# A change to a kernel

A Trainium2 kernel in Tile for eight cores. Each change is traced through the code before it is run; then its result is given, and at the end why.

## The inputs

From the reference program:

~~~python
kernel_name = 'mk_adj_preln_d2_adj_r2_3afb1b'
~~~

The reference program's inputs, by name, type and shape, before any split over the cores:

~~~text
x: bfloat16 [32, 256, 128]
adj: bfloat16 [32, 256, 256]
L0_gnn_w_se: bfloat16 [3, 128]
L0_gnn_b_se: bfloat16 [3]
L0_gnn_conv1_w: bfloat16 [128, 128, 1]
L0_gnn_bn1_g: bfloat16 [128]
L0_gnn_bn1_b: bfloat16 [128]
L0_gnn_bn1_m: bfloat16 [128]
L0_gnn_bn1_v: bfloat16 [128]
L0_gnn_conv2_w: bfloat16 [128, 128, 17]
L0_gnn_bn2_g: bfloat16 [128]
L0_gnn_bn2_b: bfloat16 [128]
L0_gnn_bn2_m: bfloat16 [128]
L0_gnn_bn2_v: bfloat16 [128]
L0_gnn_w_msg: bfloat16 [128, 128]
L0_gnn_b_msg: bfloat16 [128]
L0_gnn_w_ih: bfloat16 [384, 256]
L0_gnn_b_ih: bfloat16 [384]
L0_gnn_w_hh: bfloat16 [384, 128]
L0_gnn_b_hh: bfloat16 [384]
L1_gnn_W_a: bfloat16 [128, 128]
L1_gnn_bias: bfloat16 [1, 128]
~~~

## The kernel

This version passes the check below.

~~~python
import concourse.bass as bass
import concourse.tile as tile
from concourse import mybir
F32 = mybir.dt.float32
BF = mybir.dt.bfloat16
ALU = mybir.AluOpType
ACTF = mybir.ActivationFunctionType
ROWS = ("core_a", "core_b", "hbm")
G = 4
NEG = -9000000000000000.0 * 2.5
NP = 5
SPLIT = (3,)
ORDER = [
    4, 30, 5, 6, 0, 29, 27, 8, 7, 28, 32, 1, 2, 12, 33, 9, 10, 34, 11, 13, 35, 56, 17, 54, 14, 55, 36, 58, 3,
    15, 57, 37, 20, 60, 59, 16, 61, 31, 62, 43, 18, 38, 21, 22, 46, 63, 39, 23, 47, 48, 49, 24, 40, 25, 50,
    41, 65, 42, 26, 67, 64, 19, 111, 51, 66, 68, 69, 75, 268, 70, 71, 72, 133, 134, 44, 76, 77, 241, 78, 79,
    45, 80, 81, 52, 90, 405, 83, 84, 85, 82, 86, 53, 143, 245, 240, 73, 239, 87, 88, 91, 92, 244, 93, 460, 94,
    74, 135, 136, 243, 125, 238, 126, 127, 112, 515, 113, 114, 115, 242, 89, 128, 570, 102, 103, 104, 105,
    144, 246, 145, 107, 146, 106, 247, 147, 116, 108, 148, 149, 109, 150, 110, 151, 95, 152, 117, 118, 119,
    153, 248, 154, 155, 251, 156, 157, 250, 158, 249, 159, 160, 161, 162, 163, 164, 120, 165, 166, 121, 167,
    168, 252, 253, 254, 255, 122, 256, 130, 131, 123, 96, 184, 132, 185, 97, 186, 269, 169, 100, 98, 300, 187,
    101, 290, 99, 291, 137, 292, 170, 124, 171, 172, 173, 174, 257, 129, 180, 181, 182, 188, 258, 410, 293,
    189, 190, 175, 176, 177, 183, 178, 301, 191, 138, 139, 193, 179, 140, 141, 192, 270, 271, 142, 302, 303,
    216, 304, 201, 272, 215, 194, 273, 195, 199, 200, 217, 224, 196, 197, 198, 222, 223, 205, 282, 283, 305,
    306, 202, 307, 207, 308, 206, 309, 259, 260, 203, 261, 262, 284, 285, 218, 219, 208, 220, 264, 204, 263,
    221, 265, 337, 209, 310, 266, 311, 267, 312, 346, 313, 210, 314, 225, 274, 275, 276, 211, 277, 315, 228,
    316, 278, 317, 212, 213, 318, 226, 319, 287, 214, 288, 230, 279, 229, 280, 384, 289, 227, 231, 320, 386,
    321, 383, 281, 322, 294, 323, 324, 232, 325, 385, 326, 286, 327, 328, 387, 329, 233, 330, 331, 388, 234,
    332, 333, 334, 335, 235, 236, 295, 336, 390, 296, 297, 237, 298, 389, 360, 520, 439, 299, 465, 438, 391,
    392, 338, 441, 361, 369, 440, 393, 575, 339, 442, 340, 398, 344, 443, 345, 347, 394, 362, 363, 395, 364,
    399, 348, 341, 342, 370, 343, 444, 367, 445, 349, 350, 368, 371, 365, 366, 354, 446, 447, 352, 351, 372,
    373, 448, 396, 397, 355, 377, 400, 353, 449, 401, 453, 451, 356, 450, 452, 454, 375, 402, 374, 357, 358,
    378, 403, 376, 359, 379, 455, 404, 456, 493, 380, 494, 381, 458, 495, 496, 382, 457, 497, 406, 498, 548,
    407, 549, 408, 550, 551, 459, 409, 499, 411, 500, 414, 552, 501, 412, 461, 502, 417, 553, 413, 415, 416,
    503, 462, 508, 463, 419, 506, 504, 509, 464, 507, 421, 418, 467, 555, 468, 505, 554, 466, 420, 469, 510,
    471, 470, 422, 511, 472, 423, 473, 424, 512, 425, 426, 474, 556, 557, 513, 427, 475, 558, 514, 428, 563,
    429, 430, 476, 431, 559, 561, 562, 432, 478, 479, 564, 560, 516, 480, 481, 433, 477, 565, 482, 566, 517,
    518, 434, 567, 519, 483, 484, 485, 435, 486, 568, 521, 487, 522, 523, 526, 525, 569, 436, 488, 524, 528,
    527, 437, 489, 571, 530, 490, 572, 529, 573, 533, 534, 491, 531, 574, 492, 576, 579, 577, 532, 535, 536,
    582, 578, 580, 581, 537, 584, 538, 539, 540, 583, 541, 586, 542, 585, 599, 598, 600, 543, 601, 588, 589,
    587, 544, 602, 603, 590, 545, 591, 604, 592, 546, 605, 593, 547, 606, 594, 607, 595, 608, 596, 597, 609,
]
def input_shard_spec():
    return {"x": (ROWS, None, None), "adj": (ROWS, None, None)}
class View:
    def __init__(self, base, chain):
        self.base, self.chain = base, chain
    def _then(self, name, *a, **k):
        return View(self.base, self.chain + ((name, a, k),))
    def __getitem__(self, key):
        return self._then("__getitem__", key)
    def rearrange(self, *a, **k):
        return self._then("rearrange", *a, **k)
    def unsqueeze(self, *a):
        return self._then("unsqueeze", *a)
    def to_broadcast(self, *a):
        return self._then("to_broadcast", *a)
    def get(self):
        v = self.base.get()
        for name, a, k in self.chain:
            v = getattr(v, name)(*a, **k)
        return v
class Ref(View):
    def __init__(self, kind, shape, dtype, name, make):
        self.kind, self.shape, self.dtype, self.name, self.make = kind, shape, dtype, name, make
        self.base, self.chain, self.value = self, (), None
    def get(self):
        if self.value is None:
            self.value = self.make(self)
        return self.value
class Engine:
    def __init__(self, rec, key):
        self.rec, self.key = rec, key
    def __getattr__(self, method):
        def record(*a, **k):
            self.rec.ops.append((self.key, method, a, k))
        return record
class Recorder:
    def __init__(self, make):
        self.make, self.ops, self.count = make, [], 0
        self.V, self.S, self.P, self.T, self.Q = (Engine(self, k) for k in ("vector", "scalar", "gpsimd", "tensor", "sync"))
    def _tile(self, kind, shape, dtype, name):
        self.count += 1
        return Ref(kind, shape, dtype, f"{name}_{self.count}", self.make)
    def sb(self, shape, dtype, name):
        return self._tile("sb", shape, dtype, name)
    def ps(self, shape, dtype, name):
        return self._tile("ps", shape, dtype, name)
    def send(self, piece, y):
        self.ops.append(("send", "send", (piece, y), {}))
def program(R, ins):
    V, S, P, T, Q = R.V, R.S, R.P, R.T, R.Q
    xs = R.sb([128, G, 2, 128], BF, name="xs")
    xv = ins["x"].rearrange("g (p b) d -> p g b d", b=2)
    adj = R.sb([128, G, 2, 256], BF, name="adj")
    av = ins["adj"].rearrange("g (p b) m -> p g b m", b=2)
    vecs = R.sb([9, 128], BF, name="vecs")
    vecb = R.sb([8, 128], BF, name="vecb")
    w2 = R.sb([128, 128, 17], BF, name="w2")
    c1w = R.sb([128, 128], BF, name="c1w")
    msgw = R.sb([128, 128], BF, name="msgw")
    wih = R.sb([128, 3, 256], BF, name="wih")
    whh = R.sb([128, 3, 128], BF, name="whh")
    wa = R.sb([128, 128], BF, name="wa")
    mbias = R.sb([128, 128], BF, name="mbias")
    biasb = R.sb([128, 128], BF, name="biasb")
    ident = R.sb([128, 128], BF, name="ident")
    ones = R.sb([128, 512], BF, name="ones")
    half = R.sb([128, 128], BF, name="half")
    nhalf = R.sb([128, 8], F32, name="nhalf")
    c1p = R.sb([128, G, 2, 136], BF, name="c1p")
    UW = R.sb([128, 2, 144], BF, name="UW")
    def L(n):
        return ins["L0_gnn_" + n]
    V.memset(ident[:], 1.0)
    V.memset(nhalf[:], -0.5)
    V.memset(mbias[:], 0.0)
    P.affine_select(out=ident[:], in_=ident[:], compare_op=ALU.is_equal, fill=0.0, base=0, pattern=[[-1, 128]], channel_multiplier=1)
    Q.dma_start(out=xs[:, 0:2], in_=xv[:, 0:2])
    S.dma_start(out=c1w[:], in_=L("conv1_w").rearrange("o i k -> o (i k)"))
    for i, (n, e) in enumerate((("bn1_g", Q), ("bn2_g", Q), ("bn1_v", S), ("bn2_v", S), ("bn1_m", Q), ("bn1_b", P))):
        e.dma_start(out=vecs[i : i + 1, :], in_=L(n)[None, :])
    P.dma_start(out=vecs[6:9, :], in_=L("w_se"))
    Q.dma_start(out=w2[:], in_=L("conv2_w"))
    Q.dma_start(out=xs[:, 2:4], in_=xv[:, 2:4])
    Q.dma_start(out=adj[:, 0:2], in_=av[:, 0:2])
    Q.dma_start(out=msgw[:], in_=L("w_msg"))
    P.dma_start(out=mbias[0:1, :], in_=L("b_msg")[None, :])
    P.dma_start(out=vecb[0:1, :], in_=L("bn2_m")[None, :])
    P.dma_start(out=vecb[1:2, :], in_=L("bn2_b")[None, :])
    P.dma_start(out=vecb[2:5, :], in_=L("b_ih").rearrange("(t d) -> t d", d=128))
    Q.dma_start(out=whh[:], in_=L("w_hh").rearrange("(t p) i -> p t i", p=128))
    Q.dma_start(out=wih[:], in_=L("w_ih").rearrange("(t p) i -> p t i", p=128))
    Q.dma_start(out=vecb[5:8, :], in_=L("b_hh").rearrange("(t d) -> t d", d=128))
    Q.dma_start(out=adj[:, 2:4], in_=av[:, 2:4])
    Q.dma_start(out=wa[:], in_=ins["L1_gnn_W_a"])
    Q.dma_start(out=biasb[:], in_=ins["L1_gnn_bias"].to_broadcast((128, 128)))
    V.memset(ones[:], 1.0)
    V.memset(UW[:], -1.0)
    V.memset(c1p[:, :, :, 0:4], 0.0)
    V.memset(c1p[:, :, :, 132:136], 0.0)
    S.activation(out=half[:], in_=ident[:], func=ACTF.Copy, scale=0.5)
    warm = R.ps([128, 512], F32, name="warm")
    for _ in range(11):
        T.matmul(warm[:], lhsT=ones[:, 0:128], rhs=ones[:], start=True, stop=True)
    vt = R.sb([128, 6], F32, name="vt")
    vb = R.sb([128, 8], F32, name="vb")
    gb = R.sb([128, 2], F32, name="gb")
    wseT = R.sb([128, 3], BF, name="wseT")
    sc = R.sb([128, 2], F32, name="sc")
    tmp2 = R.sb([128, 2], F32, name="tmp2")
    bb = R.sb([128, 2], F32, name="bb")
    wT1 = R.sb([128, 2, 128], BF, name="wT1")
    w2T = R.sb([128, 17, 128], BF, name="w2T")
    gT = R.sb([128, 3, 3, 128], BF, name="gT")
    def prep_small():
        wps = R.ps([128, 3, 128], BF, name="wps")
        T.transpose(wps[:, 0, :], c1w[:], ident[:])
        T.transpose(wps[:, 1, :], msgw[:], ident[:])
        S.copy(out=wT1[:], in_=wps[:, 0:2, :])
        wp2 = R.ps([128, 9], BF, name="wp2")
        T.transpose(wp2[:], vecs[:], ident[0:9, 0:9])
        V.tensor_copy(out=vt[:], in_=wp2[:, 0:6])
        V.tensor_copy(out=wseT[:], in_=wp2[:, 6:9])
        V.tensor_scalar(out=tmp2[:], in0=vt[:, 2:4], scalar1=1e-5, scalar2=None, op0=ALU.add)
        P.tensor_tensor(out=tmp2[:], in0=tmp2[:], in1=nhalf[:, 0:2], op=ALU.pow)
        V.tensor_tensor(out=sc[:], in0=vt[:, 0:2], in1=tmp2[:], op=ALU.mult)
        V.tensor_tensor(out=bb[:, 0:1], in0=vt[:, 4:5], in1=sc[:, 0:1], op=ALU.mult)
        V.tensor_tensor(out=bb[:, 0:1], in0=vt[:, 5:6], in1=bb[:, 0:1], op=ALU.subtract)
    def prep_late():
        wp3 = R.ps([128, 8], BF, name="wp3")
        T.transpose(wp3[:], vecb[:], ident[0:8, 0:8])
        V.tensor_copy(out=vb[:], in_=wp3[:])
        V.tensor_tensor(out=bb[:, 1:2], in0=vb[:, 0:1], in1=sc[:, 1:2], op=ALU.mult)
        V.tensor_tensor(out=bb[:, 1:2], in0=vb[:, 1:2], in1=bb[:, 1:2], op=ALU.subtract)
        V.tensor_tensor(out=gb[:], in0=vb[:, 2:4], in1=vb[:, 5:7], op=ALU.add)
        V.tensor_scalar(out=gb[:], in0=gb[:], scalar1=0.5, scalar2=None, op0=ALU.mult)
    def prep_w2():
        V.tensor_scalar(out=w2[:], in0=w2[:], scalar1=sc[:, 1:2], scalar2=None, op0=ALU.mult)
        for k0 in (0, 6, 12):
            n = min(6, 17 - k0)
            p2 = R.ps([128, 6, 128], BF, name="p2")
            for k in range(n):
                T.transpose(p2[:, k, :], w2[:, :, k0 + k], ident[:])
            S.copy(out=w2T[:, k0 : k0 + n, :], in_=p2[:, 0:n, :])
    def prep_gru():
        for s in (2, 1, 0):
            p2 = R.ps([128, 3, 128], BF, name="p2g")
            for t in range(3):
                src = whh[:, t, :] if s == 2 else wih[:, t, s * 128 : (s + 1) * 128]
                T.transpose(p2[:, t, :], src, ident[:])
            S.copy(out=gT[:, s], in_=p2[:])
    h0 = R.sb([128, G, 2, 128], BF, name="h0")
    hT = R.sb([128, G, 2, 128], BF, name="hT")
    xcT = R.sb([128, G, 2, 128], BF, name="xcT")
    nmT = R.sb([128, G, 2, 128], BF, name="nmT")
    msg = R.sb([128, G, 2, 128], BF, name="msg")
    x1 = R.sb([128, G, 2, 128], BF, name="x1")
    h2 = R.sb([128, G, 2, 128], BF, name="h2")
    h2b = R.sb([128, G, 2, 128], BF, name="h2b")
    mb = R.sb([128, G, 2, 256], BF, name="mb")
    UT = R.sb([64, 2, 2, 2, 128], BF, name="UT")
    y = [R.sb([128, 256], BF, name=f"y{q}") for q in range(4)]
    def layernorm(n, src, dst):
        st = R.sb([128, n, 6], F32, name="st")
        mv = R.sb([128, n, 2], F32, name="mv")
        rs = R.sb([128, n, 1], F32, name="rs")
        for i in range(n):
            V.bn_stats(out=st[:, i, :], in_=src(i))
        for i in range(n):
            V.bn_aggr(out=mv[:, i, :], in_=st[:, i, :])
        V.tensor_scalar(out=rs[:], in0=mv[:, :, 1:2], scalar1=1e-5, scalar2=None, op0=ALU.add)
        P.tensor_tensor(out=rs[:], in0=rs[:], in1=nhalf[:, 0:n].unsqueeze(2), op=ALU.pow)
        for i in range(n):
            V.tensor_scalar(out=dst(i), in0=src(i), scalar1=mv[:, i, 0:1], scalar2=rs[:, i, :], op0=ALU.subtract, op1=ALU.mult)
    def pair(q):
        g0 = 2 * q
        gs = slice(g0, g0 + 2)
        layernorm(4, lambda i: xs[:, g0 + i // 2, i % 2, :], lambda i: h0[:, g0 + i // 2, i % 2, :])
        hp = R.ps([128, 2, 2, 128], BF, name="hp")
        for g in range(2):
            for b in range(2):
                T.transpose(hp[:, g, b, :], h0[:, g0 + g, b, :], ident[:])
        V.tensor_scalar(out=hT[:, gs], in0=hp[:], scalar1=0.0, scalar2=None, op0=ALU.max)
        cp = R.ps([128, 2, 2, 128], F32, name="cp")
        T.matmul(cp[:], lhsT=wT1[:, 0, :], rhs=hT[:, gs], start=True, stop=True)
        S.activation(out=c1p[:, gs, :, 4:132], in_=cp[:], func=ACTF.Relu, bias=bb[:, 0:1], scale=sc[:, 0:1])
        if q == 0:
            prep_w2()
            prep_late()
        sp = R.ps([128, 4, 3], F32, name="sp")
        for g in range(2):
            for b in range(2):
                T.matmul(sp[:, 2 * b + g, :], lhsT=hT[:, g0 + g, b, :], rhs=wseT[:], start=True, stop=True)
        uw = UW[:, q, 0:128].rearrange("p (n c) -> p n c", c=32)
        V.tensor_copy(out=uw[:, :, 6:9], in_=sp[:])
        V.tensor_copy(out=uw[:, :, 15:18], in_=sp[:])
        qf = R.sb([128, 4, 3], F32, name="qf")
        V.scalar_tensor_tensor(out=qf[:], in0=uw[:, :, 6:9], scalar=0.5, in1=uw[:, :, 6:9], op0=ALU.mult, op1=ALU.mult)
        V.tensor_copy(out=uw[:, :, 9:12], in_=qf[:])
        V.tensor_tensor(out=uw[:, :, 12:15], in0=qf[:], in1=uw[:, :, 9:12], op=ALU.subtract)
        mp = R.ps([128, 2, 2, 128], F32, name="mp")
        T.matmul(mp[:].rearrange("p g b d -> p (g b) d"), lhsT=ones[:, 0:128], rhs=mbias[:].unsqueeze(1).to_broadcast((128, 4, 128)), start=True, stop=True)
        for i in range(4):
            T.matmul(mp[:, i // 2, i % 2, :], lhsT=hT[:, g0 + i // 2, i % 2, :], rhs=wT1[:, 1, :], start=False, stop=True, skip_group_check=True)
        S.activation(out=msg[:, gs], in_=mp[:], func=ACTF.Relu)
        up = R.ps([64, 2, 2, 128], BF, name="up")
        for u in range(2):
            for b in range(2):
                T.transpose(up[:, u, b, :], UW[:, q, 64 * b + 9 * u : 64 * b + 9 * u + 64], ident[:])
        V.tensor_copy(out=UT[:, q], in_=up[:])
        sTs = []
        for g in range(2):
            dp = R.ps([128, 2, 256], F32, name="dp")
            r = slice(32 * g, 32 * g + 15)
            for bm in range(2):
                T.matmul(dp[:, bm, :], lhsT=UT[r, q, 0, bm, :], rhs=UT[r, q, 1], start=True, stop=True)
            a0 = R.sb([128, 2, 256], BF, name="a0")
            S.activation(out=a0[:], in_=dp[:], func=ACTF.Exp, scale=2.0)
            ap = R.ps([128, 2, 2, 128], BF, name="ap")
            avw = adj[:, g0 + g].rearrange("p b (m c) -> p b c m", c=2)
            for bm in range(2):
                for b in range(2):
                    T.transpose(ap[:, bm, b, :], avw[:, b, bm, :], ident[:])
            sT = R.sb([128, 2, 256], BF, name="sT")
            V.tensor_tensor(out=sT[:], in0=a0[:], in1=ap[:].rearrange("p c b m -> p c (b m)"), op=ALU.mult)
            sTs.append(sT)
        np_ = R.ps([128, 2, 256], F32, name="np_")
        for g in range(2):
            for bm in range(2):
                T.matmul(np_[:, g, :], lhsT=msg[:, g0 + g, bm, :], rhs=sTs[g][:, bm, :], start=(bm == 0), stop=(bm == 1))
        S.copy(out=nmT[:, gs].rearrange("p g b n -> p g (b n)"), in_=np_[:])
        cp = R.ps([128, 2, 2, 128], F32, name="cp2")
        for b in range(2):
            T.matmul(cp[:, :, b, :], lhsT=ident[:], rhs=hT[:, gs, b, :], start=True, stop=False)
            for k in range(17):
                s = b + k - 8
                T.matmul(cp[:, :, b, :], lhsT=w2T[:, k, :], rhs=c1p[:, gs, s % 2, 4 + s // 2 : 132 + s // 2], start=False, stop=(k == 16))
        S.activation(out=xcT[:, gs], in_=cp[:], func=ACTF.Relu, bias=bb[:, 1:2])
        if q == 0:
            prep_gru()
        for g in (g0, g0 + 1):
            gru(g)
    def gru(g):
        gh = R.ps([128, 256], F32, name="gh")
        rz = R.ps([128, 2, 256], F32, name="rz")
        gi = R.ps([128, 256], F32, name="gi")
        src = (xcT, nmT, hT)
        T.matmul(gh[:], lhsT=gT[:, 2, 2, :], rhs=hT[:, g], start=True, stop=True)
        for t in range(2):
            for i in (2, 1, 0):
                T.matmul(rz[:, t, :], lhsT=gT[:, i, t, :], rhs=src[i][:, g], start=(i == 2), stop=(i == 0))
        for i in (1, 0):
            T.matmul(gi[:], lhsT=gT[:, i, 2, :], rhs=src[i][:, g], start=(i == 1), stop=False)
        ghb = R.sb([128, 256], BF, name="ghb")
        r = R.sb([128, 256], BF, name="r")
        tz = R.sb([128, 256], BF, name="tz")
        z = R.sb([128, 256], BF, name="z")
        zc = R.sb([128, 256], BF, name="zc")
        qq = R.sb([128, 256], BF, name="qq")
        nn = R.sb([128, 256], BF, name="nn")
        zh = R.sb([128, 256], BF, name="zh")
        u = R.sb([128, 2, 128], BF, name="u")
        uf = u[:].rearrange("p b n -> p (b n)")
        S.activation(out=ghb[:], in_=gh[:], func=ACTF.Identity, bias=vb[:, 7:8])
        S.activation(out=r[:], in_=rz[:, 0, :], func=ACTF.Tanh, scale=0.5, bias=gb[:, 0:1])
        V.scalar_tensor_tensor(out=qq[:], in0=r[:], scalar=1.0, in1=ghb[:], op0=ALU.add, op1=ALU.mult)
        T.matmul(gi[:], lhsT=half[:], rhs=qq[:], start=False, stop=True)
        S.activation(out=tz[:], in_=rz[:, 1, :], func=ACTF.Tanh, scale=0.5, bias=gb[:, 1:2])
        V.tensor_scalar(out=z[:], in0=tz[:], scalar1=0.5, scalar2=0.5, op0=ALU.mult, op1=ALU.add)
        V.tensor_scalar(out=zc[:], in0=tz[:], scalar1=-0.5, scalar2=0.5, op0=ALU.mult, op1=ALU.add)
        V.tensor_tensor(out=zh[:], in0=z[:], in1=hT[:, g].rearrange("p b n -> p (b n)"), op=ALU.mult)
        S.activation(out=nn[:], in_=gi[:], func=ACTF.Tanh, bias=vb[:, 4:5])
        V.tensor_tensor(out=uf, in0=nn[:], in1=zc[:], op=ALU.mult)
        V.tensor_tensor(out=uf, in0=uf, in1=zh[:], op=ALU.add)
        xt = R.ps([128, 2, 128], BF, name="xt")
        for i in range(2):
            T.transpose(xt[:, i, :], u[:, i, :], ident[:])
        V.tensor_tensor(out=x1[:, g], in0=xt[:], in1=xs[:, g], op=ALU.add)
    def layer1(g):
        layernorm(2, lambda i: x1[:, g, i, :], lambda i: h2[:, g, i, :])
        tp = R.ps([128, 2, 128], BF, name="tp")
        for i in range(2):
            T.transpose(tp[:, i, :], h2[:, g, i, :], ident[:])
        h2T = R.sb([128, 256], BF, name="h2T")
        V.tensor_scalar(out=h2T[:], in0=tp[:].rearrange("p b n -> p (b n)"), scalar1=0.0, scalar2=None, op0=ALU.max)
        xpp = R.ps([128, 256], F32, name="xpp")
        T.matmul(xpp[:], lhsT=wa[:], rhs=h2T[:], start=True, stop=True)
        xpT = R.sb([128, 256], BF, name="xpT")
        S.copy(out=xpT[:], in_=xpp[:])
        xp = R.ps([128, 2, 128], F32, name="xp")
        for i in range(2):
            T.matmul(xp[:, i, :], lhsT=h2T[:, i * 128 : i * 128 + 128], rhs=wa[:], start=True, stop=True)
        V.tensor_scalar(out=h2[:, g], in0=h2[:, g], scalar1=0.0, scalar2=None, op0=ALU.max)
        P.tensor_tensor(out=h2b[:, g], in0=h2[:, g], in1=biasb[:].unsqueeze(1).to_broadcast((128, 2, 128)), op=ALU.add)
        ms = R.sb([128, 2], F32, name="ms")
        rm = R.sb([128, 2], F32, name="rm")
        a1 = R.ps([128, 2, 256], F32, name="a1")
        for b in range(2):
            T.matmul(a1[:, b, :], lhsT=xpT[:, b * 128 : (b + 1) * 128], rhs=xpT[:], start=True, stop=True)
        junk = R.sb([128, 2, 256], BF, name="junk")
        for b in range(2):
            S.activation(out=junk[:, b, :], in_=a1[:, b, :], func=ACTF.Square, accum_out=ms[:, b : b + 1])
        P.tensor_tensor(out=rm[:], in0=ms[:], in1=nhalf[:, 0:2], op=ALU.pow)
        V.tensor_scalar(out=mb[:, g], in0=adj[:, g], scalar1=0.0, scalar2=NEG, op0=ALU.is_le, op1=ALU.mult)
        xq = R.sb([128, 2, 128], BF, name="xq")
        V.tensor_tensor(out=xq[:], in0=xp[:], in1=rm[:].unsqueeze(2).to_broadcast((128, 2, 128)), op=ALU.mult)
        tq = R.ps([128, 2, 128], BF, name="tq")
        for i in range(2):
            T.transpose(tq[:, i, :], xq[:, i, :], ident[:])
        xqT = R.sb([128, 256], BF, name="xqT")
        V.tensor_copy(out=xqT[:], in_=tq[:].rearrange("p b n -> p (b n)"))
        a2 = R.ps([128, 2, 256], F32, name="a2")
        a3 = R.ps([128, 2, 256], F32, name="a3")
        for b in range(2):
            T.matmul(a3[:, b, :], lhsT=ident[:], rhs=mb[:, g, b].rearrange("p (m c) -> p c m", c=2), start=True, stop=False)
            T.matmul(a2[:, b, :], lhsT=xqT[:, b * 128 : (b + 1) * 128], rhs=xqT[:], start=True, stop=True)
            T.matmul(a3[:, b, :], lhsT=xqT[:, b * 128 : (b + 1) * 128], rhs=xqT[:], start=False, stop=True)
        e = R.sb([128, 2, 256], F32, name="e")
        for b in range(2):
            S.activation(out=e[:, b, :], in_=a2[:, b, :], func=ACTF.Abs, scale=1.5)
        t = R.sb([128, 2, 256], F32, name="t")
        nmx = R.sb([128, 2], F32, name="nmx")
        den = R.sb([128, 2, 1], F32, name="den")
        rd = R.sb([128, 2, 1], F32, name="rd")
        p_ = R.sb([128, 2, 256], BF, name="p_")
        for b in range(2):
            V.tensor_tensor_reduce(out=t[:, b, :], in0=e[:, b, :], in1=a3[:, b, :], scale=-0.4, scalar=3.0e38, op0=ALU.add, op1=ALU.min, accum_out=nmx[:, b : b + 1])
        for b in range(2):
            S.activation(out=p_[:, b, :], in_=t[:, b, :], func=ACTF.Exp, bias=nmx[:, b : b + 1], scale=-1.0, accum_out=den[:, b, :])
        pT = R.sb([128, 2, 2, 128], BF, name="pT")
        o = R.sb([128, 2, 128], BF, name="o")
        ex = R.sb([128, 2, 128], BF, name="ex")
        yv = y[g][:].rearrange("p (b d) -> p b d", b=2)
        for bs in (range(1), range(1, 2)) if g in SPLIT else (range(2),):
            n, sl = len(bs), slice(bs[0], bs[-1] + 1)
            V.reciprocal(rd[:, sl], den[:, sl])
            pt = R.ps([128, n, 2, 128], BF, name="pt")
            for b in bs:
                for c in range(2):
                    T.transpose(pt[:, b - bs[0], c, :], p_[:, b, c * 128 : (c + 1) * 128], ident[:])
            V.tensor_copy(out=pT[:, sl], in_=pt[:])
            op = R.ps([128, n, 128], F32, name="op")
            for b in bs:
                for c in range(2):
                    T.matmul(op[:, b - bs[0], :], lhsT=pT[:, b, c, :], rhs=h2b[:, g, c, :], start=(c == 0), stop=(c == 1))
            if n == 1:
                V.tensor_scalar(out=o[:, sl], in0=op[:], scalar1=rd[:, bs[0], :], scalar2=None, op0=ALU.mult)
            else:
                V.tensor_tensor(out=o[:, sl], in0=op[:], in1=rd[:, sl].to_broadcast((128, n, 128)), op=ALU.mult)
            S.activation(out=ex[:, sl], in_=o[:, sl], func=ACTF.Exp)
            V.tensor_scalar(out=ex[:, sl], in0=ex[:, sl], scalar1=1.0, scalar2=-1.0, op0=ALU.min, op1=ALU.add)
            V.tensor_tensor(out=ex[:, sl], in0=ex[:, sl], in1=o[:, sl], op=ALU.max)
            V.tensor_tensor(out=yv[:, sl], in0=ex[:, sl], in1=x1[:, g, sl], op=ALU.add)
        R.send(g, y[g][:])
    prep_small()
    pair(0)
    pair(1)
    for g in range(G):
        layer1(g)
def resolve(v):
    return v.get() if isinstance(v, View) else v
def kernel(tc, ins, outs):
    nc = tc.nc
    out = outs[0]
    out = out[:] if not isinstance(out, bass.AP) else out
    ov = out.rearrange("(r g) (p b) d -> p r g (b d)", r=8, b=2)
    ins = {k: (v[:] if not isinstance(v, bass.AP) else v) for k, v in ins.items()}
    with tc.sbuf_pool(name="cst", bufs=1) as cst, tc.psum_pool(name="ps", bufs=8) as ps:
        def make(ref):
            if ref.kind == "ps":
                return ps.tile(ref.shape, ref.dtype, tag="ps", name=ref.name)
            return cst.tile(ref.shape, ref.dtype, name=ref.name)
        R = Recorder(make)
        program(R, ins)
        every = [cst.tile([128, 8, 256], BF, name=f"every{q}") for q in range(NP)]
        order = ORDER if ORDER is not None else range(len(R.ops))
        with tc.collective(replica_groups=[list(range(8))], shared_outs=[e[:] for e in every], sems=NP) as cc:
            E = mybir.EngineType
            with tc.manual_schedule(engines={E.PE, E.DVE, E.Activation, E.Pool}):
                for i in order:
                    eng, method, a, k = R.ops[i]
                    a = [resolve(v) for v in a]
                    k = {n: resolve(v) for n, v in k.items()}
                    if eng == "send":
                        q, y = a
                        parts = [(q, every[q], slice(0, 128))] if q < 3 else [(3 + h, every[3 + h], slice(64 * h, 64 * h + 64)) for h in range(2)]
                        for s, dst, pr in parts:
                            inc = cc.remote_dma_broadcast_einops(dst[pr], y[pr], remote_sem=cc.sems[s], repeat="R p f -> S p R f")
                            cc.wait_inc(cc.sems[s], inc, acquire=[dst[pr]])
                        for s, dst, pr in parts:
                            step = 4 if len(parts) == 1 else 8
                            for r in range(0, 8, step):
                                nc.sync.dma_start(out=ov[pr, r : r + step, q], in_=dst[pr, r : r + step, :])
                    else:
                        getattr(getattr(nc, eng), method)(*a, **k)
~~~

## The check

Each version is built for the chip and then run in the instruction-level simulator with its race detector on. The run must end, and the outputs must be finite and agree with the reference within bounds. A version can fail by a data race, a semaphore race, a deadlock, NaN or inf, wrong values, a read of memory that it has not written, or a refusal by the build. The simulator fills memory that was never written with NaN and refuses most reads of bytes that still belong to an earlier tile. Tile gives a tile its slot at its first write; tiles of one tag take their slots in the order in which the code first writes them, while other ready work may be reordered; a deadlock over slots is found when the kernel is built.

## Change 1, to the kernel above

~~~diff
--- before.py
+++ after.py
@@ -1,6 +1,7 @@
 import concourse.bass as bass
 import concourse.tile as tile
 from concourse import mybir
+from concourse.replica_groups import get_cc_xor_peer_info
 F32 = mybir.dt.float32
 BF = mybir.dt.bfloat16
 ALU = mybir.AluOpType
@@ -8,7 +9,8 @@
 ROWS = ("core_a", "core_b", "hbm")
 G = 4
 NEG = -9000000000000000.0 * 2.5
-NP = 5
+NP = 4
+DIRECT = (2, 3)
 SPLIT = (3,)
 ORDER = [
     4, 30, 5, 6, 0, 29, 27, 8, 7, 28, 32, 1, 2, 12, 33, 9, 10, 34, 11, 13, 35, 56, 17, 54, 14, 55, 36, 58, 3,
@@ -424,13 +426,25 @@
                     k = {n: resolve(v) for n, v in k.items()}
                     if eng == "send":
                         q, y = a
-                        parts = [(q, every[q], slice(0, 128))] if q < 3 else [(3 + h, every[3 + h], slice(64 * h, 64 * h + 64)) for h in range(2)]
-                        for s, dst, pr in parts:
-                            inc = cc.remote_dma_broadcast_einops(dst[pr], y[pr], remote_sem=cc.sems[s], repeat="R p f -> S p R f")
-                            cc.wait_inc(cc.sems[s], inc, acquire=[dst[pr]])
-                        for s, dst, pr in parts:
-                            step = 4 if len(parts) == 1 else 8
-                            for r in range(0, 8, step):
-                                nc.sync.dma_start(out=ov[pr, r : r + step, q], in_=dst[pr, r : r + step, :])
+                        if q in DIRECT:
+                            for arm in tc.SwitchCoreId([E.Pool], n=128):
+                                rank = arm.logical % 8
+                                to = get_cc_xor_peer_info(arm.logical, rank)
+                                cc.remote_dma(
+                                    every[q][:, rank, :],
+                                    y,
+                                    remote_sem=cc.sems[q],
+                                    pid=to.peer_pid,
+                                    routing_id=to.peer_routing_id,
+                                    dma_engine_mask=to.peer_dma_mask,
+                                )
+                                if rank == 0:
+                                    inc = sum(get_cc_xor_peer_info(arm.logical + r, r).peer_dma_mask.bit_count() for r in range(8))
+                                    cc.wait_inc(cc.sems[q], inc, acquire=[every[q][:]])
+                        else:
+                            inc = cc.remote_dma_broadcast_einops(every[q][:], y, remote_sem=cc.sems[q], repeat="R p f -> S p R f")
+                            cc.wait_inc(cc.sems[q], inc, acquire=[every[q][:]])
+                        for r in range(0, 8, 4):
+                            nc.sync.dma_start(out=ov[:, r : r + 4, q], in_=every[q][:, r : r + 4, :])
                     else:
                         getattr(getattr(nc, eng), method)(*a, **k)
~~~

### Trace

1. The diff, in order.
 - A new import brings in `get_cc_xor_peer_info`.
 - `NP` goes from 5 to 4, so `every` has four tiles `[128, 8, 256]` BF and `cc.sems` has four semaphores. `DIRECT = (2, 3)` is new.
 - The `parts` split of piece 3 into 64-partition halves is gone, with semaphore index 4 and tile `every4`.
 - Pieces 2 and 3 now go through `for arm in tc.SwitchCoreId([E.Pool], n=128)`, with `cc.remote_dma` into `every[q][:, rank, :]` and a `cc.wait_inc` under `if rank == 0`.
 - Pieces 0 and 1 keep the broadcast with whole-tile operands.
 - Every piece now stores with two `nc.sync.dma_start` of four ranks each.

2. `NP` and indices. `R.send(g, y[g][:])` runs for g = 0..3, so q is 0..3. `every[q]` and `cc.sems[q]` are indexed 0..3 and four exist. No line uses index 4 any more. One tile of 8·256·2 = 4096 bytes per partition is freed, so space shrinks. This place closes.

3. `ORDER` length. It names indices into `R.ops`. The recorded program is unchanged: `R.send` appends one op per piece as before, and the branch on `DIRECT` happens at emission. No index shifts.

4. Pieces 0 and 1. `cc.remote_dma_broadcast_einops(every[q][:], y, ...)` takes `y`, which is `resolve`d to an AP of `[128, 256]`. Before, for q < 3, `y[pr]` with `pr = slice(0, 128)` was the same region. `cc.wait_inc(cc.sems[q], inc, acquire=[every[q][:]])` stands outside any branch, so every core waits for its eight contributions before the stores. These pieces are unaffected.

5. The stores. `for r in range(0, 8, 4)` gives r = 0 and r = 4, covering `every[q][:, 0:4, :]` and `[:, 4:8, :]`, to `ov[:, r : r + 4, q]` of shape `[128, 4, 256]`. Shapes match and all eight ranks are covered once. For piece 3 the former two stores of 64 partitions by eight ranks become two of 128 partitions by four ranks, the same bytes. The stores stand outside the `if q in DIRECT` block and outside the arms, so every core runs them.

6. The arms: who sends where? `rank = arm.logical % 8` and `to = get_cc_xor_peer_info(arm.logical, rank)`. By its name the helper gives the peer at `logical ^ rank`.
 - Logical 0: rank 0, peer 0, itself, slot `every[q][:, 0, :]`.
 - Logical 3: rank 3, peer 3 ^ 3 = 0, slot `every[q][:, 3, :]` on core 0.
 - Logical 7: rank 7, peer 0, slot 7 on core 0.
 - Logical 13: rank 5, peer 13 ^ 5 = 8, the base of its own group.
 Each arm issues one `cc.remote_dma`, and its peer is always rank 0 of the group. There is no inner loop over peers around that call.

7. Does the wait on rank 0 count correctly? On logical 0, `inc = sum(get_cc_xor_peer_info(arm.logical + r, r).peer_dma_mask.bit_count() for r in range(8))`. The terms are the same calls that the eight senders make: (0,0), (1,1), up to (7,7). So the expected total is the sum of the engine-mask sizes of exactly the eight incoming DMAs. How `remote_dma` turns its mask into increments is not printed, but nothing in the lines disagrees. `sems[2]` and `sems[3]` are separate, so piece 3 cannot fill the wait of piece 2. The Trainium skill says that two DMAs in flight that share a semaphore can satisfy a wait early, and that the full count is what means all data landed. Here the eight DMAs are waited on by their full sum, so a partial count cannot pass. Rank 0 holds all eight slots before its stores.

8. Does any core hang? Ranks 1 to 7 execute no `wait_inc` for q in `DIRECT`, and no increment of their own `sems[2]` or `sems[3]` is awaited. Rank 0 waits for eight sends that do not depend on rank 0's stores. No cycle appears among these lines.

9. Operand legality. The remote DMA's source `y` is a `[128, 256]` SBUF tile and its destination slice is `[128, 256]` of `every[q]`, both BF, with no PSUM operand and no cast. `y[g]` is fully written before sending: `yv[:, sl]` covers both halves, for g = 3 through two passes of `bs`. The switch is on Pool, which issued the sends' waits under the manual schedule; the builder's handling of arms inside `manual_schedule` is not printed.

10. What do ranks 1 to 7 store? The question is who writes `every[2]` and `every[3]` on, say, core 3. The writers of `every[q]` are the broadcast, used only for q = 0 and 1, and the `remote_dma`. From step 6, all eight remote DMAs of the group land on core 0, including core 3's own contribution. No memset or copy touches `every`. So on core 3, `every[2]` and `every[3]`, 2 · 8 · 256 elements in each of 128 partitions, receive nothing.

11. The reader on core 3. `nc.sync.dma_start(out=ov[:, r : r + 4, q], in_=every[q][:, r : r + 4, :])` runs there for r = 0 and 4, unguarded by rank. It reads bytes that no line wrote on that core, in every schedule. `every[q]` are separate names in `bufs=1` `cst`, so no earlier tile fills them with valid results. The simulator fills such memory with NaN, so either the read is refused or rows of the output become NaN on seven cores. Even on real memory the bytes would be leftovers.

12. Could the check overlook this? `ov` spans all eight ranks' rows on each core, and the base kernel deliberately gathers the whole result on every core. The guard `if rank == 0` suggests an intention that only rank 0's output counts. No printed line says that the other cores' outputs are ignored, and if only core 0 were examined, step 7 shows its data complete. That is the only way past the check.

13. Weighing. Counts, shapes, space and rank 0's ordering hold. The fault met on every schedule is the store from `every[2]` and `every[3]` on ranks 1 to 7, which read never-written SBUF. NaN in the output is its consequence. The forecast is a refusal for reading unwritten memory, with a real remaining chance that only rank 0 is inspected.

Verdict before the run: it reads memory that it has not written, or goes out of bounds (chance of passing: 32 in 100).

### Result

The version read memory that it had not written, or went out of bounds.

~~~text
concourse.bass_interp.WorkerFailure: Worker process crashed during simulation: 2 (exit code 1), 3 (exit code 1), 4 (exit code 1), 5 (exit code 1), 6 (exit code 1), 7 (exit code 1)
Worker 2 raised RuntimeError: Attempt to read data for sbuf tensor every2_102 (id: 8) accessed memory that's uninitialized
(The other workers' errors are in this exception's `raised`, and on stderr.)
~~~

## Trying a fix

Steps 10 and 11 found it: each `DIRECT` arm sends only to rank 0, so the join's store reads an unwritten `every[2]`, the message's `every2_102`, on workers 2 to 7. Worker 8 is not listed, likely only unreported. Piece 3 shares these lines.

~~~diff
--- before.py
+++ after.py
@@ -430,16 +430,16 @@
                             for arm in tc.SwitchCoreId([E.Pool], n=128):
                                 rank = arm.logical % 8
-                                to = get_cc_xor_peer_info(arm.logical, rank)
-                                cc.remote_dma(
-                                    every[q][:, rank, :],
-                                    y,
-                                    remote_sem=cc.sems[q],
-                                    pid=to.peer_pid,
-                                    routing_id=to.peer_routing_id,
-                                    dma_engine_mask=to.peer_dma_mask,
-                                )
-                                if rank == 0:
-                                    inc = sum(get_cc_xor_peer_info(arm.logical + r, r).peer_dma_mask.bit_count() for r in range(8))
-                                    cc.wait_inc(cc.sems[q], inc, acquire=[every[q][:]])
+                                for d in range(8):
+                                    to = get_cc_xor_peer_info(arm.logical, d)
+                                    cc.remote_dma(
+                                        every[q][:, rank, :],
+                                        y,
+                                        remote_sem=cc.sems[q],
+                                        pid=to.peer_pid,
+                                        routing_id=to.peer_routing_id,
+                                        dma_engine_mask=to.peer_dma_mask,
+                                    )
+                                inc = sum(get_cc_xor_peer_info(arm.logical ^ r, r).peer_dma_mask.bit_count() for r in range(8))
+                                cc.wait_inc(cc.sems[q], inc, acquire=[every[q][:]])
                         else:
                             inc = cc.remote_dma_broadcast_einops(every[q][:], y, remote_sem=cc.sems[q], repeat="R p f -> S p R f")
~~~

Each arm now sends its piece to all eight XOR peers, and each core announces the sum of the masks its eight senders use, so all slots of `every[2]` and `every[3]` should be written before the stores. Space is unchanged. The risks are the unprinted count rule of `remote_dma`, a limit on eight sends per arm, and the mapping of logical number to output row. A pass is likelier than not. Chance of passing: 69 in 100.

The patched version passed the check.

The pass confirms that every core's `every[2]` and `every[3]` are written before the stores and that the announced counts fit; it shows neither the XOR peer by itself nor why worker 8 is not listed. It was not run on a chip. The patch cures the fault and gives up sending to one core alone. In the cause, "`every2_102`, on workers 2 to 7" says too much: the printed error is Worker 2's.

## Why change 1 failed

The check gives the rule: a version can fail by a read of memory that it has not written, and here each core's stores read that core's own `every[2]` and `every[3]`. Before the change, `remote_dma_broadcast_einops` filled all eight slots on every core, so the unguarded stores had a writer everywhere.

A count is no substitute for that writer. The join pads the total announced under `if rank == 0` on the other arms, so their stores are released with no data. A chip (not run) would likely store leftover bytes for pieces 2 and 3 on those cores, while core 0's gather is complete by the code.

The trace in hindsight. The forecast was right; steps 6, 10 and 11 decided it, resting on the helper's name for the peer.

Step 8 is false in "no increment of their own `sems[2]` or `sems[3]` is awaited": stores after the join wait for the largest total over the arms, which the join pads on the others.

Step 9 is false in "Pool, which issued the sends' waits": `wait_inc` by default executes nothing.

Step 12 is false in "That is the only way past the check": comparing only core 0 would not help, since the read itself raised.

Step 11's "seven cores" exceeds the six workers named. Its choice between refusal and NaN is settled: a refusal, so step 13's "NaN in the output is its consequence" did not come about. The 4096 bytes and the XOR examples recount correctly, and the patched version's sum over `arm.logical ^ r` agrees with step 7's on rank 0.

To carry over. When a broadcast is replaced by sends to one core, check that every core which still reads the gather buffer has a writer for it; a padded count at the join releases readers without bringing data.
